# A change to a kernel

A Trainium2 kernel in Tile for eight cores. Each change is traced through the code before it is run; then its result is given, and at the end why.

## The inputs

From the reference program:

~~~python
kernel_name = 'mk_macaron_d1_jaxref_r4_59a0f5'
~~~

The reference program's inputs, by name, type and shape, before any split over the cores:

~~~text
L0_attn_x: bfloat16 [8, 1024, 256]
L0_attn_W: bfloat16 [256, 256]
L0_attn_k_norm_w: bfloat16 [16]
L0_attn_o_norm_w: bfloat16 [256]
L0_attn_o_norm_b: bfloat16 [256]
L0_attn_eta_raw: bfloat16 [16]
L0_attn_lam_logit: bfloat16 [16]
L0_ffn_wf: bfloat16 [256, 256]
L0_ffn_uf: bfloat16 [256, 256]
L0_ffn_bf: bfloat16 [256]
L0_ffn_wi: bfloat16 [256, 256]
L0_ffn_ui: bfloat16 [256, 256]
L0_ffn_bi: bfloat16 [256]
L0_ffn_wc: bfloat16 [256, 256]
L0_ffn_uc: bfloat16 [256, 256]
L0_ffn_bc: bfloat16 [256]
L0_ffn_wo: bfloat16 [256, 256]
L0_ffn_uo: bfloat16 [256, 256]
L0_ffn_bo: bfloat16 [256]
L0_ffn_in_c: bfloat16 [256]
~~~

## The kernel

This version passes the check below.

~~~python
import numpy as np
import ml_dtypes
import concourse.bass as bass
import concourse.tile as tile
from concourse import mybir
from concourse.libnrt import PhysicalAddress, get_dma_mask_from_physical, logical_to_physical_core_id
BF = mybir.dt.bfloat16
F32 = mybir.dt.float32
I32 = mybir.dt.int32
ALU = mybir.AluOpType
ACTF = mybir.ActivationFunctionType
GROUPS = [list(range(8))]
EPS_RMS = float(np.finfo(np.float32).eps)
def input_shard_spec():
    return {"L0_attn_x": (None, ("core_a", "core_b", "hbm"), None)}
def _consts():
    p = np.arange(128)
    bf, f, s, o = {}, {}, {}, {}
    bf["ident"] = np.eye(128)
    bf["neg"] = -np.eye(128)
    bf["m8"] = p[:, None] // 16 == np.arange(8)[None, :]
    bf["i32"] = p[:, None] % 32 == np.arange(32)[None, :]
    bf["s0"] = p[:, None] % 32 - 16 == np.arange(16)[None, :]
    bf["aug"] = (p[:, None] == np.arange(128)[None, :]) & (p[:, None] % 32 >= 16)
    f["m8"] = p[:, None] // 16 == np.arange(8)[None, :]
    f["m4"] = p[:, None] // 32 == np.arange(4)[None, :]
    f["h4"] = (p[:, None] // 16) % 4 == np.arange(4)[None, :]
    h = np.arange(16)
    s["ohbh"] = p[None, :] % 16 == h[:, None]
    s["oh4"] = p[None, :] // 32 == h[:, None] % 4
    s["hq"] = h[:, None] // 4 == np.arange(4)[None, :]
    s["id16"] = np.eye(16)
    s["ones"] = np.ones((16, 128))
    m = np.arange(33)
    j = p % 32
    to = np.zeros((33, 16, 128))
    for i in range(16):
        to[:, i, :] = (32 - m[:, None] == 16 + i - j[None, :]) & (j[None, :] < 16)
    o["to"] = to.reshape(33, 2048)
    o["e1"] = 32 - m[:, None] == j[None, :] + 1
    o["e2"] = 32 - m[:, None] == 31 - j[None, :]
    return bf, f, s, o
def _pack(d, dt):
    offs, arrs, o = {}, [], 0
    for k, v in d.items():
        offs[k] = (o, v.shape[1])
        arrs.append(v.astype(np.float32))
        o += v.shape[1]
    return np.ascontiguousarray(np.concatenate(arrs, 1).astype(dt)), offs
class K:
    pass
def kernel(tc, ins, outs):
    with tc.sbuf_pool(name="pers", bufs=1) as pp:
        _body(tc, tc.nc, pp, ins, outs)
def _body(tc, nc, pp, ins, outs):
    V, S, P, G = nc.vector, nc.scalar, nc.tensor, nc.gpsimd
    mm = nc.tensor.matmul
    packs = [_pack(d, t) for d, t in zip(_consts(), (ml_dtypes.bfloat16, np.float32, np.float32, ml_dtypes.bfloat16))]
    drams = [nc.inline_tensor(a, name=f"cst{i}") for i, (a, _) in enumerate(packs)]
    bg_aug = nc.inline_tensor(np.ascontiguousarray(np.tile(_consts()[0]["aug"], (1, 48)).astype(ml_dtypes.bfloat16)), name="bg_aug")
    bg_zero = nc.inline_tensor(np.zeros((1, 8192), ml_dtypes.bfloat16), name="bg_zero")
    ctile = [pp.tile(list(packs[i][0].shape), (BF, F32, F32)[i], name=f"cst{i}") for i in range(3)]
    def C(i, k):
        o, n = packs[i][1][k]
        return ctile[i][:, o:o + n]
    def copy(eng, out, in_, scale=None):
        if eng is S:
            return S.activation(out, in_, ACTF.Copy, **({} if scale is None else {"scale": scale}))
        if scale is None:
            return eng.tensor_copy(out, in_)
        return eng.tensor_scalar(out, in_, scale, None, op0=ALU.mult)
    late, xcp, pows = [], [], {}
    ylast, op_ = [], [None]
    def after(a, b, sync=False):
        tc.add_manual_dep(a.ins, b.ins.name, mybir.DependencyInfo(mybir.DependencyClass.Sync if sync else mybir.DependencyClass.NoSync, mybir.DependencyReason.DATA), reason="order")
    alt = [0]
    def evac(out, in_):
        alt[0] ^= 1
        copy(S if alt[0] else V, out, in_)
    x0 = pp.tile([128, 8, 256], BF, name="x0")
    X1 = pp.tile([128, 8, 256], BF, name="X1")
    x1b = pp.tile([128, 8, 256], BF, name="x1b")
    wT = {k: pp.tile([128, 2, 256], BF, name=f"T_{k}") for k in
          ("wi", "wc", "wf", "ui", "uc", "uf", "wo", "uo", "W")}
    nat = {}
    ident = C(0, "ident")
    tb = K()
    c0 = pp.tile([128, 2], BF, name="c0")
    TUr = pp.tile([128, 16 * 31], BF, name="TUr")
    TU = TUr[:, 15:495].rearrange("p (i j) -> p i j", j=30)[:, :, 0:16]
    TO = pp.tile([128, 16, 16], BF, name="TO")
    W1 = pp.tile([128, 16, 16], BF, name="W1")
    W2 = pp.tile([128, 16, 16], BF, name="W2")
    LAM = pp.tile([128, 4, 4, 16], BF, name="LAM")
    LAMP = pp.tile([128, 4, 32], BF, name="LAMP")
    onw = pp.tile([128, 256], BF, name="onw")
    onb = pp.tile([128, 256], BF, name="onb")
    rhs16 = pp.tile([128, 16], BF, name="rhs16")
    mw4 = pp.tile([128, 4], F32, name="mw4")
    bbc = pp.tile([128, 16], F32, name="bbc")
    epsr = pp.tile([128, 1], F32, name="epsr")
    nhalf = pp.tile([128, 8], F32, name="nhalf")
    dummy = pp.tile([128, 1], F32, name="dummy")
    OTbs = [pp.tile([128, 64, 8, 16], BF, name=f"OTb{h}") for h in range(2)]
    Ktms = [pp.tile([128, 4, 64, 16], BF, name=f"Ktm{h}") for h in range(2)]
    Mbs = [pp.tile([128, 48, 4, 32], BF, name=f"Mb{h}") for h in range(2)]
    Eb = pp.tile([128, 28, 4, 32], BF, name="Eb")
    Sall = pp.tile([128, 8, 64], BF, name="Sall")
    aug = C(0, "aug").rearrange("p (a y) -> p a y", a=4)[:, :, 16:32]
    xr_ = ins["L0_attn_x"][:, :, :].rearrange("b p d -> p b d")
    IN = {"W": "L0_attn_W"}
    def src(k):
        return ins[IN.get(k, "L0_ffn_" + k)]
    def rstd(pool, mv, eps, name, pw=True):
        n = mv.shape[1]
        if pw:
            r = pool.tile([128, 2, n], F32, name=f"r_{name}")
            G.tensor_scalar(r[:, 0], mv[:, :, 1], eps, None, op0=ALU.add)
            pows[name] = G.tensor_tensor(r[:, 1], r[:, 0], nhalf[:, 0:n], op=ALU.pow)
            return r[:, 1]
        t = pool.tile([128, 6, n], F32, name=f"rt_{name}")
        v, y, a, h, p, r = (t[:, k] for k in range(6))
        V.tensor_scalar(v, mv[:, :, 1], eps, None, op0=ALU.add)
        V.tensor_scalar(y.bitcast(I32), v.bitcast(I32), -0.5, float(0x5F3759DF), op0=ALU.mult, op1=ALU.add)
        for k in range(2):
            dst = h if k == 0 else r
            src_ = y if k == 0 else h
            V.tensor_tensor(a, src_, src_, op=ALU.mult)
            V.tensor_tensor(a, a, v, op=ALU.mult)
            V.tensor_scalar(a, a, -0.5, 1.5, op0=ALU.mult, op1=ALU.add)
            V.tensor_tensor(dst, a, src_, op=ALU.mult)
        return r
    def stats(pool, srcs, name):
        n = len(srcs)
        st = pool.tile([128, n, 6], F32, name=f"st_{name}")
        mv = pool.tile([128, n, 2], F32, name=f"mv_{name}")
        for k, a in enumerate(srcs):
            V.bn_stats(st[:, k, :], a)
            V.bn_aggr(mv[:, k, :], st[:, k, :])
        return mv
    natp = tc.sbuf_pool(name="nat", bufs=1)
    np_ = natp.__enter__()
    oh = np_.tile(list(packs[3][0].shape), BF, name="oh")
    def OH(k):
        o, n = packs[3][1][k]
        return oh[:, o:o + n]
    def loadw(k, eng):
        nat[k] = np_.tile([128, 2, 256], BF, name=f"n_{k}")
        eng.dma_start(out=nat[k][:], in_=src(k)[:, :].rearrange("(mc p) i -> p mc i", p=128))
    warm = np_.tile([128, 512], BF, name="warm")
    V.memset(warm[:], 0.0)
    hd = pp.tile([16, 3], BF, name="hd")
    cin = np_.tile([128, 2], BF, name="cin")
    nc.sync.dma_start(out=x0[:, 0:2, :], in_=xr_[:, 0:2, :])
    S.dma_start(out=ctile[0][:], in_=drams[0][:, :])
    for k in ("wi", "ui", "wc", "uc"):
        loadw(k, nc.sync)
    nc.sync.dma_start(out=x0[:, 2:4, :], in_=xr_[:, 2:4, :])
    for k in ("wf", "uf"):
        loadw(k, nc.sync)
    nc.sync.dma_start(out=x0[:, 4:8, :], in_=xr_[:, 4:8, :])
    for k in ("wo", "uo", "W"):
        loadw(k, nc.sync)
    V.memset(nhalf[:], -0.5)
    S.activation(dummy[:], nhalf[:, 0:1], ACTF.Sigmoid)
    V.memset(epsr[:], EPS_RMS)
    for w, bnm in (("wi", "bi"), ("wc", "bc"), ("wf", "bf"), ("wo", "bo")):
        G.dma_start(out=wT[w][127:128, 1, :], in_=ins["L0_ffn_" + bnm][:].unsqueeze(0))
    with nc.allow_non_contiguous_dma(reason="tiny"):
        G.dma_start(out=cin[:], in_=ins["L0_ffn_in_c"][:].rearrange("(m p) -> p m", p=128))
        for k, nm in enumerate(("L0_attn_lam_logit", "L0_attn_eta_raw", "L0_attn_k_norm_w")):
            G.dma_start(out=hd[:, k:k + 1], in_=ins[nm][:].unsqueeze(1))
    G.dma_start(out=ctile[2][:], in_=drams[2][:, :])
    G.dma_start(out=oh[:], in_=drams[3][:, :])
    G.dma_start(out=ctile[1][:], in_=drams[1][:, :])
    G.dma_start(out=onw[:], in_=ins["L0_attn_o_norm_w"][:].partition_broadcast(128))
    last_in = G.dma_start(out=onb[:], in_=ins["L0_attn_o_norm_b"][:].partition_broadcast(128))
    def backgrounds():
        for c in range(8):
            G.memset(OTbs[0][:, 8 * c:8 * c + 8].rearrange("p a b c -> p (a b c)").bitcast(F32), 0.0)
        for h in range(2):
            for c in range(4):
                G.memset(Ktms[h][:, c].rearrange("p b c -> p (b c)").bitcast(F32), 0.0)
        G.tensor_scalar(onw[:], onw[:], 2.0, None, op0=ALU.mult)
        G.tensor_scalar(onb[:], onb[:], 2.0, None, op0=ALU.mult)
        G.tensor_copy(Sall[:, 0, :].rearrange("p (g e) -> p g e", g=4), C(0, "s0").unsqueeze(1).to_broadcast([128, 4, 16]))
    for h in range(2):
        after(nc.sync.dma_start(out=Mbs[h][:].rearrange("p n a y -> p (n a y)"), in_=bg_aug[:, :]), last_in, True)
    nc.sync.dma_start(out=Eb[:].rearrange("p n a y -> p (n a y)"), in_=bg_aug[:, 0:28 * 128])
    nc.sync.dma_start(out=OTbs[1][:].rearrange("p a b c -> p (a b c)"), in_=bg_zero[:, :].flatten().partition_broadcast(128))
    def transpose_w(psp, k, eng, fold):
        ps = psp.tile([128, 512], F32, name="tp", tag="ps")
        for kc in range(2):
            for mc in range(2):
                o = ps[:, kc * 256 + mc * 128:kc * 256 + mc * 128 + 128]
                first = kc == 0 and mc == 0
                last = kc == 1 and mc == 1
                if fold:
                    mm(o, nat[k][:, mc, 255:256].to_broadcast([128, 128]), C(0, "neg"), start=first, stop=False)
                mm(o, nat[k][:, mc, kc * 128:kc * 128 + 128], ident, start=first and not fold, stop=last)
        if fold:
            copy(eng, wT[k][:, 0, :], ps[:, 0:256])
            copy(eng, wT[k][0:127, 1, :], ps[0:127, 256:512])
        else:
            copy(eng, wT[k][:].rearrange("p a b -> p (a b)"), ps[:])
    tbl = {}
    def tables_a(psp):
        t = pp.tile([16, 8], F32, name="hv")
        lam, oml, b = t[:, 0:1], t[:, 1:2], t[:, 3:4]
        S.activation(lam, hd[:, 0:1], ACTF.Sigmoid)
        S.activation(oml, hd[:, 0:1], ACTF.Sigmoid, scale=-1.0)
        S.activation(t[:, 2:3], hd[:, 1:2], ACTF.Tanh)
        G.tensor_tensor(b, oml, t[:, 2:3], op=ALU.mult)
        G.tensor_scalar(b, b, 1.0 / 16.0, None, op0=ALU.mult)
        G.tensor_tensor(t[:, 4:5], hd[:, 2:3], hd[:, 2:3], op=ALU.mult)
        Pd = pp.tile([16, 33], F32, name="Pd")
        sq = pp.tile([16, 6], F32, name="sq")
        G.memset(Pd[:, 32:33], 1.0)
        G.tensor_copy(Pd[:, 31:32], lam)
        G.tensor_copy(sq[:, 0:1], lam)
        for k in range(1, 6):
            G.tensor_tensor(sq[:, k:k + 1], sq[:, k - 1:k], sq[:, k - 1:k], op=ALU.mult)
            n = 1 << k
            w = min(n, 33 - n)
            G.tensor_scalar(Pd[:, 33 - n - w:33 - n], Pd[:, 33 - w:33], sq[:, k:k + 1], None, op0=ALU.mult)
        rh = pp.tile([16, 96], F32, name="rh")
        G.tensor_copy(rh[:, 0:16], C(2, "id16"))
        G.tensor_scalar(rh[:, 16:32], C(2, "id16"), b, None, op0=ALU.mult)
        G.tensor_scalar(rh[:, 32:48], C(2, "id16"), t[:, 4:5], None, op0=ALU.mult)
        G.tensor_scalar(rh[:, 48:63], Pd[:, 17:32], b, None, op0=ALU.mult)
        G.tensor_scalar(rh[:, 64:68], C(2, "hq"), Pd[:, 0:1], None, op0=ALU.mult)
        G.tensor_copy(rh[:, 63:64], t[:, 4:5])
        Vp = pp.tile([128, 31], BF, name="Vp")
        G.memset(Vp[:], 0.0)
        G.tensor_scalar(rhs16[:, 0:8], C(0, "m8"), 1.0 / 16.0, None, op0=ALU.mult)
        tbl.update(t=t, Pd=Pd, rh=rh, Vp=Vp)
    def tables_b(psp):
        t, Pd, rh, Vp = (tbl[k] for k in ("t", "Pd", "rh", "Vp"))
        ps = psp.tile([128, 512], F32, name="tp", tag="ps")
        mm(ps[0:33, 0:32], Pd[:], rh[:, 0:32], start=True, stop=True)
        mm(ps[:, 32:64], C(2, "ones"), rh[:, 16:48], start=True, stop=True)
        mm(ps[:, 64:80], C(2, "ohbh"), rh[:, 48:64], start=True, stop=True)
        mm(ps[:, 80:84], C(2, "oh4"), rh[:, 64:68], start=True, stop=True)
        PT = pp.tile([33, 32], BF, name="PT")
        hb = pp.tile([128, 52], F32, name="hb")
        S.activation(PT[:], ps[0:33, 0:32], ACTF.Copy)
        S.activation(hb[:], ps[:, 32:84], ACTF.Copy)
        w2row, vv, w2col, l32 = hb[:, 16:32], hb[:, 32:47], hb[:, 47:48], hb[:, 48:52]
        ps2 = psp.tile([128, 512], F32, name="tp", tag="ps")
        for i in range(16):
            mm(ps2[:, i * 16:i * 16 + 16], OH("to")[:, i * 128:i * 128 + 128], PT[:, 16:32], start=True, stop=True)
        mm(ps2[:, 256:272], OH("e1"), PT[:, 0:16], start=True, stop=True)
        mm(ps2[:, 272:288], OH("e2"), PT[:, 16:32], start=True, stop=True)
        S.activation(TO[:], ps2[:, 0:256].rearrange("p (i h) -> p i h", i=16), ACTF.Copy)
        e12 = pp.tile([128, 2, 16], F32, name="e12")
        S.activation(e12[:], ps2[:, 256:288].rearrange("p (a h) -> p a h", a=2), ACTF.Copy)
        S.activation(Vp[:, 0:15], vv, ACTF.Copy)
        S.activation(TUr[:].rearrange("p (i j) -> p i j", j=31), Vp[:].unsqueeze(1).to_broadcast([128, 16, 31]), ACTF.Copy)
        tbl.update(hb=hb, e12=e12)
    def tables_c():
        hb, e12 = tbl["hb"], tbl["e12"]
        w2row, w2col, l32 = hb[:, 16:32], hb[:, 47:48], hb[:, 48:52]
        ops = [G.tensor_scalar(rhs16[:, 8:16], C(0, "m8"), w2col, None, op0=ALU.mult),
               G.tensor_scalar(mw4[:], C(1, "h4"), w2col, None, op0=ALU.mult),
               G.tensor_copy(bbc[:], hb[:, 0:16]),
               G.tensor_copy(W1[:], e12[:, 0, :].unsqueeze(2).to_broadcast([128, 16, 16])),
               G.tensor_tensor(W2[:], e12[:, 1, :].unsqueeze(2).to_broadcast([128, 16, 16]),
                               w2row.unsqueeze(1).to_broadcast([128, 16, 16]), op=ALU.mult)]
        for hq in range(4):
            ops.append(G.tensor_scalar(LAM[:, hq], C(0, "i32")[:, 0:16].unsqueeze(1).to_broadcast([128, 4, 16]), l32[:, hq:hq + 1], None, op0=ALU.mult))
        ops.append(G.tensor_copy(LAMP[:, :, 0:16], LAM[:, :, 0, :]))
        ops.append(G.tensor_copy(LAMP[:, :, 16:32], C(0, "i32")[:, 16:32].unsqueeze(1).to_broadcast([128, 4, 16])))
        for k, op in enumerate(ops):
            after(op, pows["a1" if k < 2 else "a3"])
    XG = (("wi", "ui", 0), ("wf", "uf", 1), ("wc", "uc", 2))
    def ffn(ph, stages, early, hooks, finish):
        with tc.sbuf_pool(name=f"f{ph}", bufs=1) as sp, tc.sbuf_pool(name=f"g{ph}", bufs=2) as wk, \
                tc.psum_pool(name=f"pg{ph}", bufs=1) as pg, tc.psum_pool(name=f"ph{ph}", bufs=4) as php:
            xn = sp.tile([128, 8, 256], BF, name="xn")
            xT = sp.tile([128, 8, 2, 128], BF, name="xT")
            cfin = sp.tile([128, 2, 128], BF, name="cfin")
            early_ops = [V.memset(xn[:, :, 255:256], 1.0)]
            def tr(b):
                ps = php.tile([128, 512], F32, name="tr", tag="ps")
                for kc in range(2):
                    mm(ps[:, kc * 128:kc * 128 + 128], xn[:, b, kc * 128:kc * 128 + 128], ident, start=True, stop=True)
                return S.activation(xT[:, b].rearrange("p k q -> p (k q)"), ps[:, 0:256], ACTF.Copy)
            def warmup(n, t, dep=None):
                wps = pg.tile([128, 512], F32, name="warm", tag="pc1")
                for k in range(n):
                    op = mm(wps[:], t[:, 0:128], t, start=True, stop=True)
                    if dep is not None:
                        after(op, dep)
            gc = []
            def gc0():
                for s in range(2):
                    g = wk.tile([128, 256], BF, name="gc", tag=f"gc{s}")
                    early_ops.append(V.tensor_copy(g[:, 128:256].rearrange("p (a b) -> p a b", a=2), c0[:].unsqueeze(2).to_broadcast([128, 2, 64])))
                    gc.append(g)
            if ph == 1:
                warmup(6, warm[:])
            else:
                gc0()
            st = stages(xn, sp, php, lambda n: warmup(n, wT["W"][:].rearrange("p a b -> p (a b)")))
            next(st)
            if early is not None:
                early(php)
            next(st)
            xcp.append(tr(0))
            if ph == 1:
                gc0()
            next(st)
            xcp.append(tr(1))
            next(st)
            hp = []
            def hpart(q):
                ps = php.tile([128, 512], F32, name="h", tag="ps")
                for e in range(2):
                    for kc in range(2):
                        mm(ps[:, e * 256:e * 256 + 256], xT[:, 2 * q + e, kc, :], wT["wo"][:, kc, :],
                           start=(e == 0 and kc == 0), stop=False)
                hp.append(ps)
            for t in range(8):
                for s in range(2):
                    pf = pg.tile([128, 256], F32, name="pf", tag=f"pf{s}")
                    pc = pg.tile([128, 128], F32, name="pc", tag=f"pc{s}")
                    def part(which, r):
                        for w, u, g in (XG[2], XG[0], XG[1]):
                            for mc in range(2):
                                o = pc[:, mc * 64:mc * 64 + 64] if g == 2 else pf[:, g * 128 + mc * 64:g * 128 + mc * 64 + 64]
                                for kc in range(2):
                                    st = which == 0 and g != 1 and mc == 0 and kc == 0
                                    en = which == 1 and g != 0 and mc == 1 and kc == 1
                                    mm(o, wT[(w, u)[which]][:, kc, mc * 128:mc * 128 + 128], r(kc), start=st, stop=en)
                    part(0, lambda kc: xT[:, t, kc, s * 64:s * 64 + 64])
                    part(1, lambda kc: gc[s][:, 128 + kc * 64:192 + kc * 64])
                    sg = wk.tile([128, 256], BF, name="sg", tag=f"sg{s}")
                    S.activation(gc[s][:, 0:128], pc[:], ACTF.Tanh)
                    S.activation(sg[:], pf[:], ACTF.Sigmoid)
                    pr = wk.tile([128, 256], BF, name="pr", tag=f"pr{s}")
                    V.tensor_tensor(pr[:], sg[:], gc[s][:], op=ALU.mult)
                    if t < 7:
                        g = wk.tile([128, 256], BF, name="gc", tag=f"gc{s}")
                        V.tensor_tensor(g[:, 128:256], pr[:, 0:128], pr[:, 128:256], op=ALU.add)
                        gc[s] = g
                    else:
                        V.tensor_tensor(cfin[:, :, s * 64:s * 64 + 64], pr[:, 0:128].rearrange("p (a b) -> p a b", a=2),
                                        pr[:, 128:256].rearrange("p (a b) -> p a b", a=2), op=ALU.add)
                    if ph == 2:
                        next(st, None)
                if t + 2 < 8:
                    tr(t + 2)
                if ph == 1:
                    next(st, None)
                if t in hooks:
                    hooks[t](php)
                if t >= 6:
                    hpart(2 * t - 12)
                    hpart(2 * t - 11)
            for q in range(4):
                for kc in range(2):
                    mm(hp[q][:], cfin[:, kc, :], wT["uo"][:, kc, :].unsqueeze(1).to_broadcast([128, 2, 256]),
                       start=False, stop=(kc == 1))
                hh = sp.tile([128, 512], BF, name=f"hh{q}")
                S.activation(hh[:], hp[q][:], ACTF.Tanh)
                finish(q, hh)
            if 8 in hooks:
                hooks[8](php)
    xno = []
    def stages1(xn, sp, php, _):
        def prep(bs):
            n = f"l{bs[0]}"
            mv = stats(sp, [x0[:, b, :] for b in bs], n)
            r = rstd(sp, mv, 1e-5, n, bs[0] > 2)
            for k, b in enumerate(bs):
                xno.append(V.tensor_scalar(xn[:, b, 0:255], x0[:, b, 0:255], mv[:, k, 0:1], r[:, k:k + 1], op0=ALU.subtract, op1=ALU.mult))
        prep([0, 1])
        prep([2, 3])
        yield
        yield
        yield
        prep([4, 5, 6, 7])
        yield
    def early(psp):
        for n, (k, fold) in enumerate((("wi", 1), ("ui", 0), ("wc", 1), ("uc", 0), ("wf", 1), ("uf", 0))):
            transpose_w(psp, k, V if k in ("ui", "uc") else S, fold)
        V.tensor_copy(c0[:], cin[:])
    def hook_x1b(psp):
        for b in range(0, 8, 2):
            after(V.tensor_scalar(x1b[:, b:b + 2], x0[:, b:b + 2], 2.0, None, op0=ALU.mult), xno[-1])
    def hook(*fs):
        return lambda p: [f(p) for f in fs]
    hooks1 = {0: hook(tables_a, lambda p: backgrounds()), 1: lambda p: transpose_w(p, "wo", S, 1), 2: lambda p: transpose_w(p, "uo", S, 0),
              3: lambda p: transpose_w(p, "W", S, 0), 5: hook_x1b, 8: tables_b}
    lnA = []
    def fin1(q, hh):
        o = slice(2 * q, 2 * q + 2)
        V.tensor_tensor(X1[:, o, :].rearrange("p a b -> p (a b)"), hh[:], x1b[:, o, :].rearrange("p a b -> p (a b)"), op=ALU.add)
        mv = stats(pp, [X1[:, b, :] for b in (2 * q, 2 * q + 1)], f"a{q}")
        lnA.append((mv, rstd(pp, mv, 4e-5, f"a{q}")))
    ffn(1, stages1, early, hooks1, fin1)
    S.activation(dummy[:], X1[:, 7, 0:1], ACTF.Sqrt, bias=epsr[:], scale=0.0)
    natp.__exit__(None, None, None)
    tailp = tc.sbuf_pool(name="tail", bufs=1)
    tl = tailp.__enter__()
    HT = tl.tile([128, 32, 128], BF, name="HT")
    pay = tl.tile([128, 8, 64], BF, name="pay")
    Er = tl.tile([128, 8, 64], BF, name="Er")
    Sin = tl.tile([128, 8, 64], BF, name="Sin")
    def masked(out, in_, m, eng=None):
        return copy(eng or V, out, in_, m)
    tables_c()
    payop = []
    fn, pools = [None, None], {}
    def half(hb, sp, wk, ps_):
        bs = slice(4 * hb, 4 * hb + 4)
        n = f"{hb}"
        def T_(shape, name, tag=None, dt=BF):
            return sp.tile(shape, dt, name=name + n, tag=(tag or name) + n)
        def bank(name, tag="ap"):
            if "q" in pools:
                return pools["q"].tile([128, 512], F32, name=name + n, tag=tag, bufs={"ap": 4, "tn": 2, "ch": 2}[tag])
            return ps_.tile([128, 512], F32, name=name + n, tag="ps")
        OTb, Ktm, Mb = OTbs[hb], Ktms[hb], Mbs[hb]
        xn = T_([128, 4, 256], "axn")
        for k in range(4):
            mv, r = lnA[2 * hb + k // 2]
            V.tensor_scalar(xn[:, k, :], X1[:, 4 * hb + k, :], mv[:, k % 2, 0:1], r[:, k % 2:k % 2 + 1], op0=ALU.subtract, op1=ALU.mult)
        yield
        xT = T_([128, 4, 2, 128], "axT")
        sq = T_([128, 4, 2, 128], "asq", tag="asq")
        xps = []
        for k2 in range(2):
            ps = bank("xt")
            for k in range(2):
                for kc in range(2):
                    mm(ps[:, (k * 2 + kc) * 128:(k * 2 + kc) * 128 + 128], xn[:, 2 * k2 + k, kc * 128:kc * 128 + 128], ident, start=True, stop=True)
            S.activation(sq[:, 2 * k2:2 * k2 + 2].rearrange("p a b c -> p (a b c)"), ps[:], ACTF.Square)
            xps.append(ps)
        pss = bank("ss")
        for k in range(8):
            mm(pss[:, k * 16:k * 16 + 16], sq[:, k // 2, k % 2, :], rhs16[:], start=True, stop=True)
        sv = pss[:, 0:128].rearrange("p (k a h) -> p k a h", k=8, a=2)
        sk = T_([128, 8, 8], "sk", dt=F32)
        rk = T_([128, 64], "rk")
        kk = T_([128, 8, 8], "kk", dt=F32)
        S.activation(sk[:], sv[:, :, 0, :], ACTF.Sqrt, bias=epsr[:])
        skops = S.activation(kk[:], sv[:, :, 1, :], ACTF.Copy)
        with nc.allow_low_precision(reason="k is rounded to bf16 anyway, F uses the same factor"):
            V.reciprocal(rk[:], sk[:].rearrange("p a b -> p (a b)"))
        for k2 in range(2):
            after(S.activation(xT[:, 2 * k2:2 * k2 + 2].rearrange("p a b c -> p (a b c)"), xps[k2][:], ACTF.Copy), skops)
        kp = T_([128, 64, 16], "kp")
        kpf = kp[:].rearrange("p (b h) d -> p b (h d)", b=4)
        KT = T_([128, 8, 128], "KT")
        Db = T_([128, 64, 8, 16], "Db")
        KTm = Db[:].rearrange("p a b c -> p (a b c)")[:, 0:4096].rearrange("p (a k q) -> p a k q", a=4, k=8)
        for k2 in range(2):
            pr = slice(32 * k2, 32 * k2 + 32)
            V.tensor_tensor(kp[:, pr], xn[:, 2 * k2:2 * k2 + 2].rearrange("p b (h d) -> p (b h) d", d=16),
                            rk[:, pr].unsqueeze(2).to_broadcast([128, 32, 16]), op=ALU.mult)
            ps = bank("kt")
            for k in range(2):
                for kc in range(2):
                    mm(ps[:, (k * 2 + kc) * 128:(k * 2 + kc) * 128 + 128], kpf[:, 2 * k2 + k, kc * 128:kc * 128 + 128], ident, start=True, stop=True)
            copy(S, KT[:, 4 * k2:4 * k2 + 4].rearrange("p a b -> p (a b)"), ps[:])
            for a in range(4):
                masked(KTm[:, a, 4 * k2:4 * k2 + 4], KT[:, 4 * k2:4 * k2 + 4], mw4[:, a:a + 1], (V, S, V, V)[a])
        yield
        NG = T_([128, 32, 64], "NG")
        dmau = ()
        for g in range(2):
            gp = [bank("gr") for _ in range(2)]
            for a in range(4):
                for c in range(4):
                    for q in range(2):
                        s = slice(64 * q, 64 * q + 64)
                        mm(gp[q][32 * c:32 * c + 32, a * 128:a * 128 + 128], KT[s, 4 * g + a, 32 * c:32 * c + 32],
                           KTm[s, :, 4 * g + a, 32 * c:32 * c + 32], start=True, stop=True)
            for q in range(2):
                out = NG[:].rearrange("k i (g a q e) -> k g q a e i", g=2, a=4, q=2)[:, g, q]
                src_ = gp[q][:].rearrange("k (a e i) -> k a e i", a=4, e=4)
                copy((S, V)[q], out, src_)
        if dmau:
            nc.sync.dma_start(out=Db[:].rearrange("p a b c -> p (a b c)"), in_=bg_zero[:, :].flatten().partition_broadcast(128))
        yield
        T = T_([128, 16, 16, 4], "T", tag="KT")
        idv = ident.rearrange("k (a c h j) -> k a h c j", a=2, c=2, h=2)
        for ig in range(2):
            ps = bank("un")
            pv = ps[:].rearrange("p (i u j) -> p i u j", i=8, u=4)
            for k in range(8):
                for hf in range(2):
                    for c2 in range(2):
                        mm(pv[64 * c2:64 * c2 + 64, k, 2 * hf:2 * hf + 2], NG[:, 16 * hf + ig * 8 + k, :], idv[:, c2, hf], start=True, stop=True)
            V.tensor_tensor(T[:, ig * 8:ig * 8 + 8].rearrange("p i j u -> p i u j"), pv,
                            TU[:, ig * 8:ig * 8 + 8].unsqueeze(2).to_broadcast([128, 8, 4, 16]), op=ALU.mult)
        V.memset(T[:].rearrange("p i j u -> p (i j) u")[:, 0:256:17, :], 1.0)
        yield
        OT = T_([128, 64, 16], "OT", tag="asq")
        G.tensor_tensor(OT[:].rearrange("k (b h) i -> k b h i", b=4), NG[:, 16:32].rearrange("k i (b h) -> k b h i", b=4),
                        TO[:].rearrange("k i h -> k h i").unsqueeze(1).to_broadcast([128, 4, 16, 16]), op=ALU.mult)
        for c in range(4):
            nc.sync.dma_start(out=OTb[32 * c:32 * c + 16, :, 2 * c + 1, :], in_=OT[32 * c:32 * c + 16])
        R = T_([128, 64, 32], "R")
        Kt = T_([128, 64, 16], "Kt")
        w1 = W1[:].unsqueeze(1).to_broadcast([128, 4, 16, 16])
        w2 = W2[:].unsqueeze(1).to_broadcast([128, 4, 16, 16])
        kp4 = kp[:].rearrange("p (b h) d -> p b h d", b=4)
        G.tensor_tensor(R[:].rearrange("p (b h) e -> p b h e", b=4)[:, :, :, 0:16], kp4, w1, op=ALU.mult)
        late.append(G.tensor_tensor(Kt[:].rearrange("p (b h) d -> p b h d", b=4), kp4, w2, op=ALU.mult))
        for c in range(4):
            q = slice(32 * c, 32 * c + 32)
            nc.sync.dma_start(out=Ktm[q, c], in_=Kt[q])
        F = T_([128, 64], "F", dt=F32)
        G.tensor_copy(F[:].rearrange("p (a b) -> p a b", a=8), kk[:])
        for f in (rk, rk):
            G.tensor_tensor(F[:], F[:], f[:], op=ALU.mult)
        G.tensor_tensor(F[:].rearrange("p (b h) -> p b h", b=4), F[:].rearrange("p (b h) -> p b h", b=4),
                        bbc[:].unsqueeze(1).to_broadcast([128, 4, 16]), op=ALU.mult)
        G.tensor_scalar(F[:], F[:], 1.0, None, op0=ALU.add)
        for k2 in range(2):
            ps = bank("st")
            for k in range(2):
                for kc in range(2):
                    mm(ps[:, k * 256:k * 256 + 256], xT[:, 2 * k2 + k, kc, :], wT["W"][:, kc, :],
                       start=(k == 0 and kc == 0), stop=(k == 1 and kc == 1))
            rop = S.activation(R[:, 32 * k2:32 * k2 + 32, 16:32], ps[:].rearrange("p (h d) -> p h d", d=16), ACTF.Copy)
        if hb == 1:
            S.activation(dummy[:], sk[:, 0, 0:1], ACTF.Sigmoid)
        yield
        for k in range(1, 15):
            ni, nj = 15 - k, k
            tmp = wk.tile([128, 256], BF, name="tmp", tag="tmp" + n)
            tv = tmp[:, 0:ni * nj * 4].rearrange("p (i j u) -> p i j u", i=ni, j=nj)
            V.tensor_tensor(tv, T[:, k + 1:16, k, :].unsqueeze(2).to_broadcast([128, ni, nj, 4]),
                            T[:, k, 0:k, :].unsqueeze(1).to_broadcast([128, ni, nj, 4]), op=ALU.mult)
            yield
            V.tensor_tensor(T[:, k + 1:16, 0:k, :], T[:, k + 1:16, 0:k, :], tv, op=ALU.add)
            yield
        tq = T_([128, 16, 2, 2, 16], "tq", tag="axn")
        Dd = T_([128, 64, 16], "Dd", tag="axT")
        def tqc():
            for c1 in range(2):
                copy((S, V)[c1], tq[:, :, c1], T[:].rearrange("p i j (h c) -> p i c h j", c=2)[:, :, c1])
        def bk(ig):
            ps = bank("bk")
            for k in range(8):
                for c2 in range(2):
                    s = slice(64 * c2, 64 * c2 + 64)
                    mm(ps[s, k * 64:k * 64 + 64], tq[s, ig * 8 + k].rearrange("p c h j -> p (c h j)"), ident[s, s], start=True, stop=True)
            copy(S, Dd[:, :, ig * 8:ig * 8 + 8].rearrange("p q i -> p i q"), ps[:].rearrange("p (i q) -> p i q", i=8))
        def dm(u, hs, eng):
            masked(Db[:, hs, u, :], Dd[:, hs], C(1, "m8")[:, u:u + 1], eng)
        H = T_([128, 64, 32], "H", tag="NG")
        HF = R
        MT = T_([128, 4, 16, 16], "MT", tag="kp")
        Zs, Vs = {}, {}
        Dl = Db[:].rearrange("k p u i -> k p (u i)")
        Ol = OTb[:].rearrange("k p u i -> k p (u i)")
        def apply(lhs, rhs, k):
            ps = bank("ap")
            for p in range(16):
                mm(ps[:, p * 32:p * 32 + 32], lhs[:, 16 * k + p], rhs(p), start=True, stop=True)
            return ps[:].rearrange("p (a b) -> p a b", b=32)
        def a1(k):
            z = apply(Dl, lambda p: R[:, 16 * k + p, :], k)
            Zs[k] = wk.tile([128, 16, 32], BF, name="Zs", tag="Zs" + n)
            copy(S, Zs[k][:], z)
        def a2(k):
            z = apply(Ol, lambda p: Zs[k][:, p, :], k)
            Vs[k] = wk.tile([128, 16, 32], BF, name="Vs", tag="Vs" + n)
            V.tensor_tensor(Vs[k][:], z, R[:, 16 * k:16 * k + 16, :], op=ALU.add)
        def a3(k):
            z = apply(Dl, lambda p: Vs[k][:, p, :], k)
            copy(S, H[:, 16 * k:16 * k + 16, :], z)
            G.tensor_tensor(HF[:, 16 * k:16 * k + 16, :], H[:, 16 * k:16 * k + 16, :],
                            F[:, 16 * k:16 * k + 16].unsqueeze(2).to_broadcast([128, 16, 32]), op=ALU.mult)
        tr_ps = {}
        def trans(k):
            if k % 2 == 0:
                tr_ps[0] = bank("tn", "tn")
                mm(tr_ps[0][:], ident, LAM[:].rearrange("p a b c -> p (a b c)").unsqueeze(1).to_broadcast([128, 2, 256]), start=True, stop=False)
            ps = tr_ps[0]
            for p in range(16):
                r, g = p % 4, (k % 2) * 4 + p // 4
                mm(ps[32 * r:32 * r + 32, g * 64:g * 64 + 64], H[:, 16 * k + p, :], Ktm[:, :, 16 * k + p, :],
                   start=False, stop=(k % 2 == 1 and p >= 12))
            if k % 2 == 1:
                g0 = (k // 2) * 8
                copy(V, MT[:, :, g0:g0 + 8, :], ps[:].rearrange("p (g c y) -> p c g y", g=8, c=4))
        Ml = Mb[:].rearrange("p n a y -> p n (a y)")
        Mc = Mb[:].rearrange("p (c g) a y -> p c g a y", c=3)
        Pc = [None] + [T_([128, 16, 64], f"P{c}", tag=("KT", "axn", "axT")[c])[:, :, 0:32] for c in range(3)]
        PbT = Db[:].rearrange("p a b c -> p (a b c)").rearrange("p (c g a y) -> p c g a y", c=4, g=16, a=4)
        pform = hb == 1
        def chain(gh):
            gs = slice(8 * gh, 8 * gh + 8)
            if pform:
                ps = bank("p0", "ch")
                mm(ps[:, 0:256], ident, LAMP[:].rearrange("p a b -> p (a b)").unsqueeze(1).to_broadcast([128, 2, 128]), start=True, stop=False)
                for k in (2 * gh, 2 * gh + 1):
                    for p in range(16):
                        r, g = p % 4, (k % 2) * 4 + p // 4
                        mm(ps[32 * r:32 * r + 16, g * 32:g * 32 + 32], Ktm[:, 0, 16 * k + p, :], H[:, 16 * k + p, :],
                           start=False, stop=(k % 2 == 1 and p >= 12))
                copy(S, Pc[1][:, gs], ps[:, 0:256].rearrange("p (g y) -> p g y", g=8))
                yield
            for cs in ([slice(1, 2), slice(2, 3)] if hb and gh else [slice(int(pform), 3)]):
                for a in range(4):
                    masked(Mc[:, cs, gs, a, 0:16], MT[:, cs, gs, :], C(1, "m4")[:, a:a + 1], (V, V, V if hb and gh else S, V)[a])
            yield
            for c in range(pform, 3):
                ps = bank("ch", "ch")
                for g in range(8):
                    mm(ps[:, g * 32:g * 32 + 32], Ml[:, c * 16 + 8 * gh + g], C(0, "i32") if c == 0 else Pc[c][:, 8 * gh + g, :], start=True, stop=True)
                copy(S, Pc[c + 1][:, gs], ps[:, 0:256].rearrange("p (g y) -> p g y", g=8))
                yield
            for a in range(4):
                masked(PbT[:, 2, gs, a, :], Pc[3][:, gs], C(1, "m4")[:, a:a + 1], (V, S, V, V)[a])
            yield
            ps = bank("py", "ch")
            for g in range(8):
                mm(ps[:, g * 16:g * 16 + 16], PbT[:, 2, 8 * gh + g].rearrange("p a y -> p (a y)"), MT[:, 3, 8 * gh + g, :], start=True, stop=True)
            yield
            payop.append(V.tensor_copy(pay[:, 4 * hb + 2 * gh:4 * hb + 2 * gh + 2, :].rearrange("p b e -> p (b e)"), ps[:, 0:128]))
            yield
        def ht(g4):
            ps = bank("ht")
            for k in range(4):
                g = g4 * 4 + k
                mm(ps[:, k * 128:k * 128 + 128], HF[:, 4 * g:4 * g + 4, :].rearrange("p a b -> p (a b)"), ident, start=True, stop=True)
            copy(S, HT[:, 16 * hb + 4 * g4:16 * hb + 4 * g4 + 4, :].rearrange("p g t -> p (g t)"), ps[:])
        def hm(c, a, eng):
            return masked(PbT[:, c - 1, :, a, :], Pc[c], C(1, "m4")[:, a:a + 1], eng)
        def hh(c):
            ps = bank("hh")
            q = slice(32 * c, 32 * c + 32)
            for g in range(16):
                op = mm(ps[:, g * 32:g * 32 + 32], PbT[:, c - 1, g].rearrange("p a y -> p (a y)"), HT[:, 16 * hb + g, q], start=True, stop=True)
                if g == 0:
                    first = op
            copy(S, HT[:, 16 * hb:16 * hb + 16, q], ps[:].rearrange("p (g t) -> p g t", g=16))
            return first
        fn[hb] = dict(tq=tqc, bk=bk, dm=dm, a1=a1, a2=a2, a3=a3, trans=trans, chain=chain, ht=ht, hm=hm, hh=hh)
        yield
    ET = mybir.EngineType
    with tc.sbuf_pool(name="att", bufs=1) as sp, tc.sbuf_pool(name="atw", bufs=2) as wk:
        with tc.psum_pool(name="aps0", bufs=4) as pa0, tc.psum_pool(name="aps1", bufs=4) as pa1:
            gens = [half(0, sp, wk, pa0), half(1, sp, wk, pa1)]
            def run(seq):
                for k in seq:
                    next(gens[k])
            run((0, 1, 0, 0, 1, 0, 1, 0))
            with tc.manual_schedule(engines={ET.PE, ET.Activation, ET.DVE}):
                run([0, 0] * 3 + [1, 1])
        pqp = tc.psum_pool(name="apq", bufs=1)
        pq = pools["q"] = pqp.__enter__()
        with tc.manual_schedule(engines={ET.PE, ET.Activation, ET.DVE}):
            run([0, 1] * 22)
            run((0,))
            f0 = fn[0]
            f0["tq"]()
            f0["bk"](0)
            f0["bk"](1)
            run([1] * 7)
            f1 = fn[1]
            lo, hi, al = slice(0, 32), slice(32, 64), slice(0, 64)
            f1["tq"]()
            for u in range(8):
                f0["dm"](u, lo, (V, V, S, V, V, S, V, V)[u])
            ch = [(f0, 0), (f0, 1), (f0, 2), (f0, 3), (f1, 0), (f1, 1), (f1, 2), (f1, 3)]
            def st(nm, i):
                if 0 <= i < 8:
                    ch[i][0][nm](ch[i][1])
            st("a1", 0)
            for u in range(8):
                f0["dm"](u, hi, (V, V, S, V, V, S, V, V)[u])
            f1["bk"](0)
            f1["bk"](1)
            dm1 = list(range(8))
            act = []
            for i in range(0, 11):
                st("a1", i + 1)
                st("a2", i)
                if i < 3:
                    for _ in range(3):
                        if dm1:
                            f1["dm"](dm1.pop(0), al, V)
                for k in {8: (0,), 9: (1, 2), 10: (3,)}.get(i, ()):
                    f0["ht"](k)
                st("a3", i - 1)
                st("trans", i - 2)
                for g in act:
                    next(g, None)
                if i in (3, 5, 7, 9):
                    f = ch[i - 2][0]
                    act.append(f["chain"](((i - 3) // 2) % 2))
                    next(act[-1])
            more = True
            while more:
                more = False
                for g in act[::-1]:
                    more |= next(g, 0) is None
            for a in range(4):
                f0["hm"](1, a, G)
            for a in range(4):
                f1["hm"](2, a, G)
        cctx = tc.collective(replica_groups=GROUPS, shared_outs=[Er[:], Sin[:]], sems=2)
        cc = cctx.__enter__()
        inc = cc.remote_dma_broadcast_einops(Er[:], pay[:], remote_sem=cc.sems[0], rearrange="R p S f -> S p R f")
        cc.wait_inc(cc.sems[0], inc, acquire=[Er[:]])
        for b in range(8):
            op = G.tensor_tensor(x1b[:, b, :], X1[:, b, :], onb[:], op=ALU.add)
            after(op, late[0])
        def emask(lo, hi):
            for a in range(4):
                masked(Eb[:, 4 * lo:4 * hi, a, 0:16], Er[:, lo:hi, :].rearrange("p q (g y) -> p (q g) y", g=4), C(1, "m4")[:, a:a + 1])
        with tc.manual_schedule(engines={ET.PE, ET.Activation, ET.DVE}):
            pf = pq.tile([128, 512], F32, name="pf", tag="ch", bufs=2)
            after(f0["hh"](3), payop[3])
            f1["ht"](0)
            for a in range(4):
                op = f0["hm"](2, a, V)
                if a == 0:
                    after(op, payop[3])
            f1["ht"](1)
            emask(0, 1)
            slots = [lambda: f1["ht"](2), lambda: f1["ht"](3), lambda: f0["hh"](2), lambda: f0["hh"](1), lambda: f1["hh"](3), lambda: f1["hh"](1), lambda: f1["hh"](2)]
            for q in range(7):
                ps = pf[:, 64 * q:64 * q + 64]
                for g in range(4):
                    mm(ps[:, g * 16:g * 16 + 16], Eb[:, q * 4 + g].rearrange("p a y -> p (a y)"), Sall[:, q, g * 16:g * 16 + 16], start=True, stop=True)
                copy(V, Sall[:, q + 1, :], ps[:, 0:64])
                if q < 3:
                    emask(2 * q + 1, 2 * q + 3)
                else:
                    f1["hm"](1, q - 3, V)
                if q < 6:
                    slots[q]()
        inc = cc.remote_dma_broadcast_einops(Sin[:], Sall[:], remote_sem=cc.sems[1], rearrange="R p S f -> S p R f")
        slots[6]()
        cc.wait_inc(cc.sems[1], inc, acquire=[Sin[:]])
        pqp.__exit__(None, None, None)
        cctx.__exit__(None, None, None)
    gatp = tc.sbuf_pool(name="gat", bufs=1)
    gp = gatp.__enter__()
    x2 = gp.tile([128, 8, 256], BF, name="x2")
    Sb = Eb[:].rearrange("p n a y -> p (n a y)")[:, 0:2048].rearrange("p (n a e) -> p n a e", n=32, a=4)
    every = [gp.tile([128, 8, 512], BF, name=f"every{q}") for q in range(4)]
    sbop = []
    for a in (1, 0, 2, 3):
        sbop[:] = [masked(Sb[:, :, a, :], Sin[:].rearrange("p b (g e) -> p (b g) e", g=4), C(1, "m4")[:, a:a + 1], (V, S, V, V)[a])]
    ypsum = {}
    def stages2(xn, sp, php, warm):
        yns, ybs, rn = {}, {}, {}
        def ymm(q):
            ybs[q] = php.tile([128, 512], F32, name="y", tag="ps")
            for e in range(2):
                for hq in range(4):
                    g = (2 * q + e) * 4 + hq
                    ylast.append(mm(ybs[q][:, e * 256 + hq * 64:e * 256 + hq * 64 + 64], HT[:, g, :],
                                    Sb[:, g].rearrange("p a e -> p (a e)"), start=True, stop=True))
        def yv(b):
            return ybs[b // 2][:, (b % 2) * 256:(b % 2) * 256 + 256]
        def pa(bs, dep=None):
            n, b0 = len(bs), bs[0]
            r, nm = rn[min(b0, 4)]
            k0 = max(0, b0 - 4)
            yn = yns[b0] = sp.tile([128, n, 256], BF, name=f"yn{b0}")
            for k in range(n):
                op = S.activation(yn[:, k, :], yv(bs[k]), ACTF.Identity, bias=nm[:, k0 + k:k0 + k + 1], scale=r[:, k0 + k:k0 + k + 1])
                if dep is not None:
                    after(op, dep)
        zr = {}
        def onw_(bs, eng):
            eng.tensor_tensor(yns[bs[0]][:], yns[bs[0]][:], onw[:].unsqueeze(1).to_broadcast([128, len(bs), 256]), op=ALU.mult)
        def add_(bs):
            bsl = slice(bs[0], bs[0] + len(bs))
            V.tensor_tensor(x2[:, bsl, :], yns[bs[0]][:], x1b[:, bsl, :], op=ALU.add)
        def zbn(bs, k):
            if k == 0:
                zr[bs[0]] = [sp.tile([128, len(bs), 6], F32, name=f"zs{bs[0]}"), sp.tile([128, len(bs), 2], F32, name=f"zm{bs[0]}")]
            V.bn_stats(zr[bs[0]][0][:, k, :], x2[:, bs[k], :])
        def zag(bs):
            st_, mv = zr[bs[0]]
            for k in range(len(bs)):
                V.bn_aggr(mv[:, k, :], st_[:, k, :])
            zr[bs[0]].append(rstd(sp, mv, 4e-5, f"z{bs[0]}"))
        ys = {}
        def ybn(b):
            ys[b] = sp.tile([128, 6], F32, name=f"ys{b}")
            V.bn_stats(ys[b][:], yv(b))
        def yag(bs):
            n, b0 = len(bs), bs[0]
            mv = sp.tile([128, n, 2], F32, name=f"ym{b0}")
            for k, b in enumerate(bs):
                V.bn_aggr(mv[:, k, :], ys[b][:])
            rn[b0] = (rstd(sp, mv, 1e-5, f"y{b0}"), sp.tile([128, n], F32, name=f"nm{b0}"), mv)
        def ynm(b0):
            r, nm, mv = rn[b0]
            V.scalar_tensor_tensor(nm[:], mv[:, :, 0], -1.0, r, op0=ALU.mult, op1=ALU.mult)
            rn[b0] = (r, nm)
        sw = {}
        def asum(bs):
            n, b0 = len(bs), bs[0]
            sm = sp.tile([128, 2, n], F32, name=f"sm{b0}")
            w = sp.tile([128, 4, n], F32, name=f"sw{b0}")
            sw[b0] = (sm, w)
            for k, b in enumerate(bs):
                jk = sp.tile([128, 256], BF, name="junk", tag="junk")
                S.activation(jk[:], yv(b), ACTF.Identity, accum_out=sm[:, 0, k:k + 1])
                S.activation(jk[:], yv(b), ACTF.Square, accum_out=sm[:, 1, k:k + 1])
        def avar(b0):
            sm, w = sw[b0]
            n = w.shape[2]
            V.tensor_scalar(w[:, 0], sm[:, 0], -1.0 / 256.0, None, op0=ALU.mult)
            V.tensor_scalar(w[:, 1], sm[:, 1], 1.0 / 256.0, 1e-5, op0=ALU.mult, op1=ALU.add)
            V.tensor_tensor(w[:, 2], w[:, 0], w[:, 0], op=ALU.mult)
            V.tensor_tensor(w[:, 1], w[:, 1], w[:, 2], op=ALU.subtract)
            G.tensor_tensor(w[:, 3], w[:, 1], nhalf[:, 0:n], op=ALU.pow)
        def anm(b0):
            _, w = sw[b0]
            V.tensor_tensor(w[:, 2], w[:, 0], w[:, 3], op=ALU.mult)
            rn[b0] = (w[:, 3], w[:, 2])
        def xn_(bs, k):
            _, mv, r = zr[bs[0]]
            V.tensor_scalar(xn[:, bs[k], 0:255], x2[:, bs[k], 0:255], mv[:, k, 0:1], r[:, k:k + 1], op0=ALU.subtract, op1=ALU.mult)
        for q in range(4):
            ymm(q)
        warm(13)
        g0, g1, g2, g3 = [0, 1], [2, 3], [4, 5], [6, 7]
        asum(g1)
        ybn(0)
        ybn(1)
        yag(g0)
        ybn(4)
        ybn(5)
        ynm(0)
        pa(g0)
        ybn(6)
        avar(2)
        ybn(7)
        yag(g2 + g3)
        onw_(g0, V)
        add_(g0)
        anm(2)
        pa(g1)
        zbn(g0, 0)
        zbn(g0, 1)
        zag(g0)
        ynm(4)
        pa(g2)
        onw_(g1, V)
        add_(g1)
        xn_(g0, 0)
        xn_(g0, 1)
        yield
        zbn(g1, 0)
        zbn(g1, 1)
        zag(g1)
        onw_(g2, V)
        add_(g2)
        yield
        pa(g3)
        onw_(g3, G)
        yield
        xn_(g1, 0)
        xn_(g1, 1)
        yield
        zbn(g2, 0)
        yield
        zbn(g2, 1)
        zag(g2)
        yield
        add_(g3)
        yield
        xn_(g2, 0)
        yield
        xn_(g2, 1)
        yield
        zbn(g3, 0)
        yield
        zbn(g3, 1)
        zag(g3)
        yield
        yield
        xn_(g3, 0)
        yield
        xn_(g3, 1)
    xo = x0
    def fin2(q, hh):
        o = slice(2 * q, 2 * q + 2)
        V.tensor_tensor(hh[:], hh[:], x2[:, o, :].rearrange("p a b -> p (a b)"), op=ALU.add)
        V.tensor_scalar(xo[:, o, :].rearrange("p a b -> p (a b)"), hh[:], 0.5, None, op0=ALU.mult)
    def clear(q):
        def f(_):
            for k in range(4):
                G.memset(every[q][:, 2 * k:2 * k + 2].rearrange("p r f -> p (r f)").bitcast(F32), 0.0)
        return f
    with tc.manual_schedule(engines={ET.PE, ET.Activation, ET.DVE, ET.Pool}):
        ffn(2, stages2, None, {4 + q: clear(q) for q in range(4)}, fin2)
    xv = xo[:].rearrange("p (q e) d -> p q (e d)", q=4)
    with tc.collective(replica_groups=GROUPS, shared_outs=[e[:] for e in every], sems=4) as cc:
        for arm in tc.SwitchCoreId([mybir.EngineType.Pool], n=512):
            r = arm.logical % 8
            ps = arm.pa.phys
            p0 = logical_to_physical_core_id(arm.logical % 128 - r, arm.node_id_4, trn_type="TRN2")
            to, me = PhysicalAddress.from_phys(p0), PhysicalAddress.from_phys(ps)
            if r == 0:
                cc.wait_entry_barrier(synchronizes=[every[0][:]])
                continue
            reach = get_dma_mask_from_physical(ps % 128, p0 % 128)
            av = [e for e in range(16) if reach >> e & 1]
            mask = sum(1 << av[(4 * r + k) % len(av)] for k in range(4))
            for q in range(4):
                cc.remote_dma(every[q][:, r, :], xv[:, q], remote_sem=cc.sems[q], pid=to.pnc, routing_id=to.rid, dma_engine_mask=mask)
                for own in (0xffff, 0x0fff):
                    cc.remote_sem_update(cc.sems[q], pid=me.pnc, routing_id=me.rid, dma_engine_mask=own)
        for q in range(4):
            cc.wait_inc(cc.sems[q], 28, acquire=[every[q][:]])
    for q in range(4):
        ov = outs[0][2 * q:2 * q + 2, :, :].rearrange("b (r p) d -> p r b d", p=128)
        nc.sync.dma_start(out=ov[:, 0], in_=xv[:, q].rearrange("p (b d) -> p b d", b=2))
        for r in range(1, 8):
            (nc.sync, nc.scalar)[r % 2].dma_start(out=ov[:, r], in_=every[q][:, r, :].rearrange("p (b d) -> p b d", b=2))
    gatp.__exit__(None, None, None)
    tailp.__exit__(None, None, None)
~~~

## The check

Each version is built for the chip and then run in the instruction-level simulator with its race detector on. The run must end, and the outputs must be finite and agree with the reference within bounds. A version can fail by a data race, a semaphore race, a deadlock, NaN or inf, wrong values, a read of memory that it has not written, or a refusal by the build. The simulator fills memory that was never written with NaN and refuses most reads of bytes that still belong to an earlier tile. Tile gives a tile its slot at its first write; tiles of one tag take their slots in the order in which the code first writes them, while other ready work may be reordered; a deadlock over slots is found when the kernel is built.

## Change 1, to the kernel above

~~~diff
--- before.py
+++ after.py
@@ -588,7 +588,11 @@
                    start=False, stop=(k % 2 == 1 and p >= 12))
             if k % 2 == 1:
                 g0 = (k // 2) * 8
-                copy(V, MT[:, :, g0:g0 + 8, :], ps[:].rearrange("p (g c y) -> p c g y", g=8, c=4))
+                if hb and k == 3:
+                    copy(V, MT[:, 0:3, g0:g0 + 8, :], ps[:].rearrange("p (g c y) -> p c g y", g=8, c=4)[:, 0:3])
+                    copy(S, MT[:, 3:4, g0:g0 + 8, :], ps[:].rearrange("p (g c y) -> p c g y", g=8, c=4)[:, 3:4])
+                else:
+                    copy(V, MT[:, :, g0:g0 + 8, :], ps[:].rearrange("p (g c y) -> p c g y", g=8, c=4))
         Ml = Mb[:].rearrange("p n a y -> p n (a y)")
         Mc = Mb[:].rearrange("p (c g) a y -> p c g a y", c=3)
         Pc = [None] + [T_([128, 16, 64], f"P{c}", tag=("KT", "axn", "axT")[c])[:, :, 0:32] for c in range(3)]
@@ -687,21 +691,23 @@
                     for _ in range(3):
                         if dm1:
                             f1["dm"](dm1.pop(0), al, V)
-                for k in {8: (0,), 9: (1, 2), 10: (3,)}.get(i, ()):
-                    f0["ht"](k)
                 st("a3", i - 1)
                 st("trans", i - 2)
-                for g in act:
+                for g in act[::-1]:
                     next(g, None)
+                if i > 7:
+                    f0["ht"](i - 8)
                 if i in (3, 5, 7, 9):
                     f = ch[i - 2][0]
                     act.append(f["chain"](((i - 3) // 2) % 2))
                     next(act[-1])
-            more = True
+            more, hm0 = True, [0, 1, 2, 3]
             while more:
                 more = False
                 for g in act[::-1]:
                     more |= next(g, 0) is None
+                if hm0:
+                    f0["hm"](2, hm0.pop(), V)
             for a in range(4):
                 f0["hm"](1, a, G)
             for a in range(4):
@@ -713,29 +719,27 @@
         for b in range(8):
             op = G.tensor_tensor(x1b[:, b, :], X1[:, b, :], onb[:], op=ALU.add)
             after(op, late[0])
-        def emask(lo, hi):
-            for a in range(4):
+        def emask(al, lo, hi):
+            for a in al:
                 masked(Eb[:, 4 * lo:4 * hi, a, 0:16], Er[:, lo:hi, :].rearrange("p q (g y) -> p (q g) y", g=4), C(1, "m4")[:, a:a + 1])
         with tc.manual_schedule(engines={ET.PE, ET.Activation, ET.DVE}):
             pf = pq.tile([128, 512], F32, name="pf", tag="ch", bufs=2)
             after(f0["hh"](3), payop[3])
-            f1["ht"](0)
+            f0["ht"](3)
             for a in range(4):
-                op = f0["hm"](2, a, V)
+                op = f1["hm"](1, a, V)
                 if a == 0:
                     after(op, payop[3])
-            f1["ht"](1)
-            emask(0, 1)
-            slots = [lambda: f1["ht"](2), lambda: f1["ht"](3), lambda: f0["hh"](2), lambda: f0["hh"](1), lambda: f1["hh"](3), lambda: f1["hh"](1), lambda: f1["hh"](2)]
+            f1["ht"](0)
+            emask(range(4), 0, 3)
+            slots = [lambda k=k: f1["ht"](k) for k in (1, 2, 3)] + [lambda: f0["hh"](2), lambda: f0["hh"](1), lambda: f1["hh"](3), lambda: (f1["hh"](1), f1["hh"](2))]
             for q in range(7):
                 ps = pf[:, 64 * q:64 * q + 64]
                 for g in range(4):
                     mm(ps[:, g * 16:g * 16 + 16], Eb[:, q * 4 + g].rearrange("p a y -> p (a y)"), Sall[:, q, g * 16:g * 16 + 16], start=True, stop=True)
                 copy(V, Sall[:, q + 1, :], ps[:, 0:64])
                 if q < 3:
-                    emask(2 * q + 1, 2 * q + 3)
-                else:
-                    f1["hm"](1, q - 3, V)
+                    emask(((0, 1), (2,), (3,))[q], 3, 7)
                 if q < 6:
                     slots[q]()
         inc = cc.remote_dma_broadcast_einops(Sin[:], Sall[:], remote_sem=cc.sems[1], rearrange="R p S f -> S p R f")
~~~

### Trace

1. The hunks in order.
- `trans`: for `hb and k == 3` the MT evacuation splits into `MT[:, 0:3]` on V and `MT[:, 3:4]` on S, both from the one `tn` bank.
- The i loop: the table `{8: (0,), 9: (1, 2), 10: (3,)}` of `f0["ht"]` goes. `act` is walked in reverse, and `if i > 7: f0["ht"](i - 8)` follows it. The `ap` and `ch` banks and HT are touched.
- The drain loop: `f0["hm"](2, hm0.pop(), V)` is added, reading Pc[2] and writing PbT[:, 1] of half 0.
- `emask` takes a list of `a` values.
- Third manual block: `f0["ht"](3)` now comes after `f0["hh"](3)`; `f1["hm"](1, a, V)` replaces `f0["hm"](2, a, V)`; `f1["ht"](0)` is followed by `emask(range(4), 0, 3)`; `slots` is rebuilt.
- The q loop: `emask(((0, 1), (2,), (3,))[q], 3, 7)` replaces the pairs of cores, and the `else` with `f1["hm"](1, q - 3, V)` goes.

2. MT split. The source view is `p c g y` with c = 4, so `[:, 0:3]` and `[:, 3:4]` cover it, and the outputs `MT[:, 0:3, 8:16, :]` and `MT[:, 3:4, 8:16, :]` cover the old range. S reads fp32 PSUM and writes bf16 SBUF, which is legal. Could V and S collide in the bank? The Trainium skill (PSUM page) says two engines reading one bank and quadrant collide. Both reads are of the one tile `ps`, and Tile serializes a same-bank pair of two engines within a tensor. `py` reads `MT[:, 3, ...]`, a tracked read-after-write on S's copy. This closes.

3. Reversed `act` with `ch` at two banks. Chains start at i = 3 (half 0, gh 0), 5 (half 0, gh 1), 7 (half 1, gh 0) and 9 (half 1, gh 1). Half 0's steps are: masks, c0, c1, c2, PbT masks, py, pay copy. The chain from 3 runs its `py` at i = 8 and its pay copy at i = 9. Can a held `py` bank block PE for ever?
- At i = 8 the order of allocations is chain 7 (step 2: masks, no bank), chain 5 (step 4, one bank, copied at once by S), chain 3 (`py`).
- At i = 9 chain 7 (step 3) takes the bank chain 5 has already had copied out, and then chain 3 copies `py` on V.
At most one `py` bank is held while another bank is free. In the drain the walk was already reversed. No cycle appears.

4. `hm0` in the drain. Is all of `[3, 2, 1, 0]` popped? Chain 9 has `pform`, so its steps are p0, masks, c1, c2, PbT masks, py, pay copy. It has done step 1 at i = 9 and step 2 at i = 10. The drain gives steps 3 to 7 and then one exhausted pass: six passes, four pops. Pc[2] of half 0 was complete when chain 5 did step 3 at i = 7. PbT[:, 1] lies in half 0's Db, whose last Dl reader is a3 of stage 3, issued at i = 4. Those are tracked accesses on one tile, so this closes, and `f0["hh"](2)` in slots[3] finds its mask.

5. `f1["hm"](1, a, V)`: Pc[1] of half 1 comes from the p0 step, complete for gh 0 at i = 7 and gh 1 at i = 9. It writes PbT[:, 0] of half 1, read by `f1["hh"](1)` in slots[6]. All four values of `a` are issued before the q loop. Closed.

6. `emask`. `emask(range(4), 0, 3)` fills Eb[0:12], all four `a`, for q = 0, 1, 2. Trips q = 0, 1, 2 add `a` = 0 and 1, then 2, then 3 over `lo=3, hi=7`, Eb[12:28]. At q = 3 PE reads `Eb[:, 12 + g]`, with every `a` written by trip 2. Closed.

7. `ht` of half 0. `range(0, 11)` ends at i = 10, so `f0["ht"](i - 8)` gives ht(0) at i = 8, ht(1) at 9 and ht(2) at 10. With `copy(S, HT[:, 16 * hb + 4 * g4:16 * hb + 4 * g4 + 4, :]...)` these write HT groups 0–3, 4–7 and 8–11. Who writes groups 12–15? Of the `ht` calls only ht(3), now in the third manual block.

8. What reads groups 12–15 before that? The third block opens with `after(f0["hh"](3), payop[3])` and only then `f0["ht"](3)`. In `hh(3)`, q = `slice(96, 128)`, and the loop `for g in range(16)` uses `HT[:, 16 * hb + g, q]` as the moving operand:
- g = 0: HT[:, 0, 96:128], written by ht(0).
- g = 8: HT[:, 8, 96:128], written by ht(2).
- g = 12 to 15: HT[:, 12..15, 96:128], with no writer yet.

Could the scheduler move ht(3) ahead? The block is under `tc.manual_schedule(engines={ET.PE, ET.Activation, ET.DVE})`, which fixes PE and Activation in written order, and no dependency points from a later write to an earlier read. The `after` only delays the first matmul behind payop[3]. So PE reads these 128 columns of HT unwritten on every schedule.

9. What is in those bytes? HT is `tl.tile([128, 32, 128], BF)`, first written by ht(0), from pool `tail`, entered just after `natp.__exit__`. Groups 12–15 are bytes 3072–4095 of the tile in each partition. They hold what the released `nat` pool left there, or NaN if nothing was ever written there. Exact addresses are not printed. In either case it is a read with no producer in HT.

10. Would it be harmless otherwise? `hh(3)` writes its result to HT[:, 0:16, 96:128]; then ht(3) transposes HF and overwrites groups 12–15 over all 128 columns. So the NaN or stale product would vanish, and the needed multiplication by PbT[:, 2] would be lost for groups 12–15 in c = 3. No later `f0["hh"](3)` exists, since slots holds only f0 hh(2) and hh(1). `ymm` reads HT[:, g, :] for g = 12–15, so batch 3 would be wrong in its last 32 rows. That is a second, later consequence.

11. Remaining slots: f1 ht(0) before the loop, ht(1), ht(2), ht(3) in slots 0–2 and `f1["hh"](3)` only in slots[5]. `lambda k=k` binds each k. The tuple of hh(1), hh(2) in slots[6] follows all of them. Half 1 is ordered properly.

12. Weighing. The split copy, chain order and Er masks hold. The certain fault is the order of hh(3) and ht(3) of half 0, met on every schedule: the first event is a matmul reading HT groups 12–15 without a prior write. A NaN in that product or the finally wrong values come after that read. The forecast is a refusal at that read.

Verdict before the run: it reads memory that it has not written, or goes out of bounds (chance of passing: 3 in 100).

### Result

The version read memory that it had not written, or went out of bounds.

~~~text
concourse.bass_interp.WorkerFailure: Worker process crashed during simulation: 1 (exit code 1), 2 (exit code 1), 3 (exit code 1), 4 (exit code 1), 5 (exit code 1), 6 (exit code 1), 7 (exit code 1), 8 (exit code 1)
Worker 1 raised RuntimeError: Attempt to read data for sbuf tensor HT_1073 (id: 141) accessed memory that's potentially conflicting with
- oh_138 (line 143, id: 44)
(The other workers' errors are in this exception's `raised`, and on stderr.)
~~~

## Trying a fix

Step 8 of the trace found this fault. Worker 1's refusal names `HT_1073` as the tensor read and `oh_138`, a tile of the released pool `nat`, as the earlier owner: groups 12 to 15 still lack their write by `f0["ht"](3)` when `f0["hh"](3)` reads them.

~~~diff
--- before.py
+++ after.py
@@ -725,6 +725,6 @@
         with tc.manual_schedule(engines={ET.PE, ET.Activation, ET.DVE}):
             pf = pq.tile([128, 512], F32, name="pf", tag="ch", bufs=2)
+            f0["ht"](3)
             after(f0["hh"](3), payop[3])
-            f0["ht"](3)
             for a in range(4):
                 op = f1["hm"](1, a, V)
~~~

With the swap, all 16 groups of half 0's HT are written before `hh(3)` reads them, and no later `ht` overwrites its product. `ht(3)` needs only HF from a3 of stage 3, issued at i = 4, and one of four `ap` banks, evacuated at once by Activation. Half 1's slots already run `ht` before `hh`. The remaining risk is a second fault hidden behind this one in the reordered chains or Er masks, but their counts and banks close, so it weighs little. Chance of passing: 92 in 100.

The patched version passed the check.

The run confirms that the swapped order passes the check; it was not run on a chip. The patch cures the fault: groups 12 to 15 now have their producer. It gives up having `hh(3)` issued ahead of `ht(3)`, an order that could not be correct. The split copy, chain order and masks of the change stay. By the code, issuing `f0["ht"](3)` at the end of the second manual block would also serve; that was not run.

## Why change 1 failed

The rule comes from the check: it refuses most reads of bytes that still belong to an earlier tile, so each range of a tile that such a read takes needs its write before the read. Before the change, the table `{8: (0,), 9: (1, 2), 10: (3,)}` issued all four `f0["ht"]` calls in the second manual block, ahead of every `hh`.

By the code a chip would be harmed too. `hh(3)` would multiply stale bytes, and the later `ht(3)` would overwrite groups 12 to 15 over all 128 columns, so the factor of `PbT[:, 2]` would be missing there when `ymm` reads HT. Not run on a chip.

The trace in hindsight. The forecast was right. Steps 7 and 8 decided it, and both hold; the patched version, which swaps just those two calls, passed. Step 9 left the content of the bytes open between stale data and NaN; the refusal shows that at least some of them still belonged to a tile of the `nat` pool.

Step 3 holds on a recount. Chain 7 takes its `p0` bank in the `next(act[-1])` at i = 7, so at i = 8 it is at masks, and chain 5's steps at i = 5, 6, 7, 8 are masks, c0, c1, c2, so c2 is its step 4. Step 4's "when chain 5 did step 3 at i = 7" also recounts correctly: c1 writes Pc[2].

To carry over. When a change moves a call that fills part of a tile from one block to another, list which groups of the tile each reader loops over and check that every one has been written earlier in the fixed order.
